# A change to a kernel

A Trainium2 kernel in raw Bass. Each change is traced through the code before it is run; then its result is given, and at the end why.

## The inputs

From the reference program:

~~~python
kernel_name = 'mk_adj_preln_d1_adj_r2_8ef8c2'
_drawn_inputs = setup_inputs
def setup_inputs(seed: int=0):
    np.random.seed(seed)
    _w = jnp.asarray
    def _rec_inputs():
        import jax
        import jax.numpy as jnp
        _gk = jax.random.key(seed)
        x = 7.22e-05 + 1 * jax.random.normal(jax.random.fold_in(_gk, 1), (32, 256, 128), jnp.float32)
        _a = jax.random.bernoulli(jax.random.fold_in(_gk, 2), 0.0078125, (32, 256, 256))
        _af = _a.astype(jnp.float32)
        adj = _af
        _nm = jnp.ones((32, 256), dtype=bool)
        nodemask = jnp.where(_nm, 1.0, 0.0).astype(jnp.float32)
        return (x, adj, nodemask)
    x, adj, nodemask = _rec_inputs()
    def _L0_gnn_setup():
        import jax, jax.numpy as jnp
        import numpy as np
        B, N, D, C, L = (64, 256, 128, 128, 5)
        EDGE_P = 0.02
        def _gru_cell(m, h, w_ih, w_hh, b_ih, b_hh):
            gi = m @ w_ih.T + b_ih
            gh = h @ w_hh.T + b_hh
            i_r, i_z, i_n = jnp.split(gi, 3, axis=-1)
            h_r, h_z, h_n = jnp.split(gh, 3, axis=-1)
            r = jax.nn.sigmoid(i_r + h_r)
            z = jax.nn.sigmoid(i_z + h_z)
            n = jnp.tanh(i_n + r * h_n)
            return (1.0 - z) * n + z * h
        key = jax.random.key(seed)
        ks = jax.random.split(key, 8)
        x = jax.random.normal(ks[0], (B, N, D), dtype=jnp.float32)
        adj = (jax.random.uniform(ks[1], (B, N, N)) < EDGE_P).astype(jnp.float32)
        mask = jnp.ones((B, N), dtype=jnp.float32)
        s = 1.0 / np.sqrt(C).astype(np.float32)
        weight = jax.random.uniform(ks[2], (L, C, C), minval=-s, maxval=s, dtype=jnp.float32)
        w_ih = jax.random.uniform(ks[3], (3 * C, C), minval=-s, maxval=s, dtype=jnp.float32)
        w_hh = jax.random.uniform(ks[4], (3 * C, C), minval=-s, maxval=s, dtype=jnp.float32)
        b_ih = jax.random.uniform(ks[5], (3 * C,), minval=-s, maxval=s, dtype=jnp.float32)
        b_hh = jax.random.uniform(ks[6], (3 * C,), minval=-s, maxval=s, dtype=jnp.float32)
        return dict(x=x, adj=adj, mask=mask, weight=weight, w_ih=w_ih, w_hh=w_hh, b_ih=b_ih, b_hh=b_hh)
    _L0_gnn_all = _L0_gnn_setup()
    _L0_gnn_in = {k: v for k, v in _L0_gnn_all.items() if k in ('weight', 'w_ih', 'w_hh', 'b_ih', 'b_hh')}
    del _L0_gnn_all
    return {'x': x, 'adj': adj, 'nodemask': nodemask, 'L0_gnn_weight': _L0_gnn_in['weight'], 'L0_gnn_w_ih': _L0_gnn_in['w_ih'], 'L0_gnn_w_hh': _L0_gnn_in['w_hh'], 'L0_gnn_b_ih': _L0_gnn_in['b_ih'], 'L0_gnn_b_hh': _L0_gnn_in['b_hh']}
def setup_inputs(seed=0):
    import zlib
    import numpy as np
    out = dict(_drawn_inputs(seed))
    spreads = {}
    factors = {}
    for name, (base, spread) in spreads.items():
        noise = np.random.default_rng([zlib.crc32(name.encode()), seed]).standard_normal(out[name].shape)
        drawn = base * np.exp(spread * noise) if base else spread * noise
        out[name] = jnp.asarray(drawn.astype(out[name].dtype))
    for name, factor in factors.items():
        out[name] = (out[name] * factor).astype(out[name].dtype)
    return out
~~~

## The kernel

This version passes the check below. Lines that stand in the diff are not repeated here, as marked.

~~~python
from contextlib import ExitStack
import concourse.bass as bass
from concourse import mybir
FP32 = mybir.dt.float32
FP16 = mybir.dt.float16
I32 = mybir.dt.int32
ALU = mybir.AluOpType
ACT = mybir.ActivationFunctionType
AX = mybir.AxisListType
B, N, D, L = 32, 256, 128, 5
G3 = 3 * D
PAIRS = B // 2
COLS = 2 * N
# ... lines 14 to 19 stand in the diff
S_A = 1.0 / 16.0
S_AGG = S_H * S_A
S_V = 2.0 ** 14
def gnn_program(nc, x, adj, nodemask, weight, w_ih, w_hh, b_ih, b_hh, out):
    x_v = x.rearrange("(t b) (k q) d -> t q (b k) d", b=2, q=128)
    adj_v = adj.rearrange("(t b) (k q) j -> t q (b k) j", b=2, q=128)
    out_v = out.rearrange("(t b) (k q) d -> t q (b k) d", b=2, q=128)
    mask_v = nodemask.rearrange("b (k q) -> (b k) q", q=128)
    ctx = ExitStack()
    with ctx:
        def sb(name, shape, dt):
            return ctx.enter_context(nc.sbuf_tensor(name, shape, dt))
        def pb(name, shape, dt=FP32):
            return ctx.enter_context(nc.psum_tensor(name, shape, dt))
        def sem(name):
            return ctx.enter_context(nc.semaphore(name))
# ... lines 36 to 42 stand in the diff
        ident = sb("ident", [128, 128], FP32)
        ident16 = sb("ident16", [128, 128], FP16)
        ones_row = sb("ones_row", [1, 128], FP32)
        minus_half = sb("minus_half", [128, CH], FP32)
        eps = sb("eps", [128, CH], FP32)
        rows = sb("rows", [70, 128], FP32)
        mask_t = sb("mask_t", [128, 2 * B], FP32)
        bias = sb("bias", [128, 6], FP32)
# ... lines 51 to 57 stand in the diff
        stats = [sb(f"stats{i}", [128, CH, 6], FP32) for i in range(2)]
        moments = [sb(f"moments{i}", [128, CH, 2], FP32) for i in range(2)]
        var_eps = [sb(f"var_eps{i}", [128, CH], FP32) for i in range(2)]
        rstd = [sb(f"rstd{i}", [128, CH], FP32) for i in range(2)]
        xn = [sb(f"xn{i}", [128, CH, D], FP32) for i in range(2)]
        agg = [sb(f"agg{i}", [128, 2, COLS], FP16) for i in range(2)]
        ru = [sb(f"ru{i}", [128, COLS], FP32) for i in range(2)]
# ... lines 65 to 77 stand in the diff
        y = [adj_in[i][:, 2:4, :].rearrange("p a c -> p (a c)") for i in range(2)]
        p_r = pb("p_r", [128, COLS])
        p_z = pb("p_z", [128, COLS])
# ... lines 81 to 93 stand in the diff
        s_ident = sem("ident_ready")
        s_ones = sem("ones_ready")
# ... lines 96 to 101 stand in the diff
        s_moments = sem("moments_ready")
        s_var = sem("var_eps_ready")
        s_rstd = sem("rstd_ready")
        s_xn = sem("xn_ready")
# ... lines 106 to 113 stand in the diff
        s_agglo = sem("agg_lo_ready")
        s_pr = sem("p_r_done")
        s_pz = sem("p_z_done")
        s_pin = sem("p_in_done")
        s_r = sem("r_ready")
        s_z = sem("z_ready")
        s_t = sem("t_ready")
        s_u = sem("u_ready")
        s_n = sem("n_ready")
        s_v = sem("v_own")
        s_zh = sem("zh_ready")
# ... lines 125 to 137 stand in the diff
            eng.wait_ge(s, count)
        def slot(s):
            return s % PAIRS if isinstance(s, int) else s & (PAIRS - 1)
# ... lines 141 to 156 stand in the diff
                for k in range(2):
                    step(i * 2 + k, LAST + 4 + k)
            for s in range(STEPS - 2, STEPS + 3):
                step(s, s)
        def first(k):
            return 0 <= k < PAIRS
        def inner(k):
            return 0 <= k < LAST
        def end(k):
            return LAST <= k < STEPS
        def real(k):
# ... lines 168 to 245 stand in the diff
                    wait(pe, s_ym, o)
                    for c in range(CH):
                        t = nc.tensor.transpose(p_x[:, c * 128:(c + 1) * 128],
# ... lines 249 to 279 stand in the diff
                    hi, lo = hT[:, slot(s), 0, :], hT[:, slot(s), 1, :]
                    ahi, alo = agg[k % 2][:, 0, :], agg[k % 2][:, 1, :]
                    def products(bank, gate, table, data, start, stop):
                        c = gate * D
                        nc.tensor.matmul(bank[:, :], table[:, 0, c:c + D], data[0], start=start, stop=False)
# ... lines 285 to 290 stand in the diff
                    products(p_r, 0, WT, (hi, lo), True, False)
                    wait(pe, s_agglo, s + 1)
                    products(p_r, 0, V, (ahi, alo), False, True).then_inc(s_pr, 1)
                    wait(pe, s_z, s)
                    products(p_z, 1, WT, (hi, lo), True, False)
                    products(p_z, 1, V, (ahi, alo), False, True).then_inc(s_pz, 1)
                    wait(pe, s_u, s)
                    products(p_in, 2, V, (ahi, alo), True, True).then_inc(s_pin, 1)
# ... lines 299 to 320 stand in the diff
                    nc.scalar.activation(hT[:, slot(o), 0, :], h[:, slot(o), :], ACT.Copy).then_inc(s_hi, 1)
# ... lines 322 to 333 stand in the diff
                if real(k + 1):
                    a = s + 1
# ... lines 336 to 349 stand in the diff
                    wait(act, s_pz, s + 1)
                    wait(act, s_hnew, s - 1)
                    nc.scalar.activation(z[k % 2][:, :], p_z[:, :], ACT.Sigmoid, bias=bias_z[:, :],
                                         scale=scales[:, 2:3]).then_inc(s_z, 1)
            run(act, step)
        @block.vector
        def _(dve):
            own = [0]
            def chained(ins):
# ... lines 359 to 436 stand in the diff
                if real(k - 1):
                    o, w = s - 1, (k - 1) % 2
                    wait(dve, s_n, o + 1)
                    nc.vector.scalar_tensor_tensor(n[w][:, :], z[w][:, :], 1.0, n[w][:, :],
                                                   ALU.subtract, ALU.mult).then_inc(s_v, 1)
                    wait(dve, s_v, o + 1)
                    wait(dve, s_zh, o + 1)
                    if end(k - 1):
                        wait(dve, s_ty, o - LAST - 1)
                        target = h_end[w]
                    else:
# ... lines 448 to 461 stand in the diff
                    nc.vector.tensor_tensor(agg[w][:, 1, :], p_agg[:, :], agg[w][:, 0, :], ALU.subtract
                                            ).then_inc(s_agglo, 1)
                if real(k):
                    if k == 0:
                        dve.wait_ge(s_bias, 2)
# ... lines 467 to 473 stand in the diff
            nc.gpsimd.memset(minus_half[:, :], -0.5)
            nc.gpsimd.memset(eps[:, :], EPS).then_inc(s_pool_own, 1)
            nc.gpsimd.memset(ident[:, :], 0.0).then_inc(s_pool_own, 1)
            pool.wait_ge(s_pool_own, 2)
            nc.gpsimd.affine_select(out=ident[:, :], in_=ident[:, :], compare_op=ALU.not_equal, fill=1.0, base=0,
                                    pattern=[[-1, 128]], channel_multiplier=1).then_inc(s_ident, 1)
# ... lines 480 to 487 stand in the diff
                    wait(pool, s_var, q + 1)
                    nc.gpsimd.tensor_tensor(rstd[w][:, :], var_eps[w][:, :], minus_half[:, :], ALU.pow
                                            ).then_inc(s_rstd, 1)
                if inner(k - 2):
                    o = s - 2
# ... lines 493 to 500 stand in the diff
                if end(k - 2):
                    o = s - 2 - LAST
                    w = k % 2
                    wait(pool, s_ym, o + 1)
                    nc.gpsimd.tensor_tensor(y[w], y[w], xs[:, slot(o), :, :].rearrange("p c d -> p (c d)"), ALU.add
                                            ).then_inc(s_y, 1)
                if real(k):
                    wait(pool, s_z, s + 1)
                    wait(pool, s_hnew, s - 1)
                    nc.gpsimd.tensor_tensor(zh[k % 2][:, :], z[k % 2][:, :], h[:, slot(s), :], ALU.mult
                                            ).then_inc(s_zh, 1)
            run(pool, step)
_INS = ["x", "adj", "nodemask", "L0_gnn_weight", "L0_gnn_w_ih", "L0_gnn_w_hh", "L0_gnn_b_ih", "L0_gnn_b_hh"]
def kernel(**inputs):
    import numpy as _np
    import concourse.bacc as _bacc
    from concourse import mybir as _mybir
    from concourse.bass_utils import run_bass_kernel_spmd as _run
    nc = _bacc.Bacc("TRN2", target_bir_lowering=False, num_devices=1)
    arrays, args = {}, []
    for name in _INS:
        a = _np.ascontiguousarray(inputs[name])
        arrays[f"in_{name}"] = a
        args.append(nc.dram_tensor(f"in_{name}", a.shape, _mybir.dt.from_np(a.dtype), kind="ExternalInput").ap())
    args.append(nc.dram_tensor("out_0", (B, N, D), FP32, kind="ExternalOutput").ap())
    gnn_program(nc, *args)
    return _run(nc, [arrays], core_ids=[0]).results[0]["out_0"]
~~~

## The check

Each version is built for the chip and then run in the instruction-level simulator with its race detector on. The run must end, and the outputs must be finite and agree with the reference within bounds. A version can fail by a data race, a semaphore race, a deadlock, NaN or inf, wrong values, a read of memory that it has not written, or a refusal by the build. The simulator fills memory that was never written with NaN and refuses most reads of bytes that still belong to an earlier tile. The race detector takes semaphore waits and drains, with what follows from them, as order. Queue order serves between TensorE's matmuls and transposes, except in the row-tile case below; on another engine it does not order a compute instruction's write after an earlier compute instruction's read, whatever the distance. It also counts as data races, when nothing orders them, two engines on one PSUM bank and 32-partition quadrant, reads included; two matmuls from different row tiles of one tiling mode into one bank and quadrant; and two Pool instructions in which different Q7 cores both read or both write the same 16 partitions, the cores being counted from each operand's start partition. A wait on an engine's compute instruction covers its earlier compute instructions. Most reads of SBUF or PSUM bytes last written under another tensor's name are refused, padding included.

## Change 1, to the kernel above

~~~diff
--- before.py
+++ after.py
@@ -14,6 +14,10 @@
 LOG_PAIRS = PAIRS.bit_length() - 1
 CH = COLS // 128
 STEPS = L * PAIRS
+PREP = 5
+RAW_PAIR = PREP + 3
+LOOP_END = (PAIRS - PREP) // 2 * 2
+X_GROUPS = [0, 2, PREP, PREP + 4, PAIRS]
 LAST = STEPS - PAIRS
 EPS = 1e-5
 S_H = 256.0
@@ -36,7 +40,7 @@
         xs = sb("xs", [128, PAIRS, CH, D], FP32)
         h = sb("h", [128, PAIRS, COLS], FP32)
         hT = sb("hT", [128, PAIRS, 2, COLS], FP16)
-        hN = sb("hN", [128, PAIRS, CH, 2, D], FP16)
+        hN = sb("hN", [128, PAIRS, 2, CH, D], FP16)
         A = sb("A", [128, PAIRS, CH, N], FP16)
         VT = sb("VT", [128, L, 2, G3], FP16)
         WT = sb("WT", [128, 2, G3], FP16)
@@ -51,7 +55,7 @@
         bias_r = sb("bias_r", [128, 1], FP32)
         bias_z = sb("bias_z", [128, 1], FP32)
         bias_hn = sb("bias_hn", [128, 1], FP32)
-        w_max = sb("w_max", [128, 2], FP32)
+        w_max = sb("w_max", [128, L + 2], FP32)
         top = sb("top", [1, 4], FP32)
         scales = sb("scales", [128, 3], FP32)
         adj_in = [sb(f"adj_in{i}", [128, CH, N], FP32) for i in range(2)]
@@ -65,13 +69,13 @@
         z = [sb(f"z{i}", [128, COLS], FP32) for i in range(2)]
         n = [sb(f"n{i}", [128, COLS], FP32) for i in range(2)]
         zh = [sb(f"zh{i}", [128, COLS], FP32) for i in range(2)]
-        raw = h[:, 8:PAIRS, :].rearrange("p a c -> p (a c)")
+        raw = h[:, RAW_PAIR:PAIRS, :].rearrange("p a c -> p (a c)")
         w_raw = raw[:, 0:640].rearrange("p (l e) -> p l e", l=L)
         ih_raw = raw[:, 640:1024].rearrange("p (g e) -> p g e", g=3)
         hh_raw = raw[:, 1024:1408].rearrange("p (g e) -> p g e", g=3)
         ihT = raw[:, 1408:1792]
         wlT = raw[:, 1792:2432].rearrange("p (l d) -> p l d", l=L)
-        raw2 = hT[:, 8:PAIRS, :, :].rearrange("p a t c -> p (a t c)").bitcast(FP32)
+        raw2 = hT[:, RAW_PAIR:PAIRS, :, :].rearrange("p a t c -> p (a t c)").bitcast(FP32)
         vf = raw2[:, 0:L * G3].rearrange("p (l f) -> p l f", l=L)
         wf = raw2[:, L * G3:(L + 1) * G3]
         h_end = [adj_in[i][:, 0:2, :].rearrange("p a c -> p (a c)") for i in range(2)]
@@ -81,13 +85,13 @@
         p_in = pb("p_in", [128, COLS])
         p_hn = pb("p_hn", [128, COLS])
         p_agg = pb("p_agg", [128, COLS])
-        p_tr = pb("p_tr", [128, CH, 2, D], FP16)
-        p_tp = pb("p_tp", [128, CH, 2, D], FP16)
         p_x = pb("p_x", [128, COLS])
-        v_banks = [p_r, p_z, p_in, p_agg, p_tr[:, :, :, :].rearrange("p c t d -> p (c t d)").bitcast(FP32)]
+        p_s0 = pb("p_s0", [128, COLS])
+        p_s1 = pb("p_s1", [128, COLS])
+        v_banks = [p_r, p_s0, p_agg, p_z, p_in]
         s_small_in = sem("small_in")
         s_w_in = [sem(f"w_in{i}") for i in range(3)]
-        s_x_in = [sem(f"x_in{i}") for i in range(2)]
+        s_x_in = [sem(f"x_in{i}") for i in range(4)]
         s_adj_in = [sem(f"adj_in_sem{i}") for i in range(2)]
         s_out = [sem(f"out_sent{i}") for i in range(2)]
         s_pool_own = sem("pool_own")
@@ -96,6 +100,7 @@
         s_dve_own = sem("dve_own")
         s_pe_setup = sem("pe_setup")
         s_setup_used = sem("setup_used")
+        s_whi = sem("weights_hi")
         s_weights = sem("weights_ready")
         s_bias = sem("bias_ready")
         s_stats_own = sem("stats_own")
@@ -106,8 +111,7 @@
         s_tx = sem("tx_done")
         s_h0hi = sem("h0_hi_ready")
         s_h0lo = sem("h0_lo_ready")
-        s_tp = sem("tp_done")
-        s_hn0 = sem("hn0_ready")
+        s_hn0 = [sem(f"hN0_ready{i}") for i in range(2)]
         s_a = sem("a_ready")
         s_agg = sem("agg_done")
         s_agghi = sem("agg_hi_ready")
@@ -125,13 +129,12 @@
         s_hnew = sem("h_new_ready")
         s_hi = sem("hi_ready")
         s_lo = sem("lo_ready")
-        s_tr = sem("tr_done")
-        s_hn = sem("hN_ready")
+        s_hn = [sem(f"hN_ready{i}") for i in range(2)]
         s_ty = sem("ty_done")
         s_ym = sem("y_masked")
         s_y = sem("y_ready")
         block = ctx.enter_context(nc.Block())
-        OWN_MAX, OWN_TOP, OWN_SCALES = 4, 9, 10
+        OWN_MAX, OWN_TOP = 4, 9
         def wait(eng, s, count):
             if isinstance(count, int) and count <= 0:
                 return
@@ -141,16 +144,16 @@
         def half(s):
             return s >> 1
         def run(eng, step):
-            for s in range(-4, 4):
+            for s in range(-PREP, 4):
                 step(s, s)
-            with eng.Fori(2, 6) as i:
+            with eng.Fori(2, LOOP_END // 2) as i:
                 for k in range(2):
                     step(i * 2 + k, 4 + k)
-            for s in range(12, 16):
+            for s in range(LOOP_END, PAIRS):
                 step(s, s)
-            with eng.Fori(8, LAST // 2) as i:
+            with eng.Fori(PAIRS // 2, LAST // 2) as i:
                 for k in range(2):
-                    step(i * 2 + k, 16 + k)
+                    step(i * 2 + k, PAIRS + k)
             for s in range(LAST, LAST + 4):
                 step(s, s)
             with eng.Fori(LAST // 2 + 2, STEPS // 2 - 1) as i:
@@ -168,78 +171,81 @@
             return 0 <= k < STEPS
         @block.sync
         def _(sp):
+            def load_x(g):
+                pairs = slice(X_GROUPS[g], X_GROUPS[g + 1])
+                sp.dma_start(xs[:, pairs, :, :].rearrange("q t c d -> q (t c) d"),
+                             x_v[pairs].rearrange("t q c d -> q (t c) d")
+                             ).then_inc(s_x_in[g], 16)
             sp.dma_start(ih_raw, w_ih.rearrange("(g f) e -> f g e", g=3)).then_inc(s_w_in[0], 16)
             sp.dma_start(w_raw, weight.rearrange("l d e -> d l e")).then_inc(s_w_in[2], 16)
-            sp.dma_start(hh_raw, w_hh.rearrange("(g f) e -> f g e", g=3)).then_inc(s_w_in[1], 16)
-            def load(q, k):
-                pair = nc.s_assert_within(q, 0, PAIRS - 1, skip_runtime_bounds_check_because="the loop ends there")
-                wait(sp, s_moments, q - 1)
-                sp.dma_start(xs[:, pair, :, :], x_v[pair]).then_inc(s_x_in[k % 2], 16)
-                wait(sp, s_a, q - 1)
-                sp.dma_start(adj_in[k % 2][:, :, :], adj_v[pair]).then_inc(s_adj_in[k % 2], 16)
-            for q in range(2):
-                load(q, q)
-            with sp.Fori(1, PAIRS // 2) as i:
-                for k in range(2):
-                    load(i * 2 + k, k)
-            def store(o, k):
-                pair = nc.s_assert_within(o, 0, PAIRS - 1, skip_runtime_bounds_check_because="the loop ends there")
-                wait(sp, s_y, o + 1)
-                sp.dma_start(out_v[pair], y[k % 2].rearrange("p (c d) -> p c d", c=CH)).then_inc(s_out[k % 2], 16)
-            with sp.Fori(0, PAIRS // 2) as i:
-                for k in range(2):
-                    store(i * 2 + k, k)
-            for k in range(2):
-                sp.wait_ge(s_out[k], 16 * (PAIRS // 2))
+            load_x(0)
+            def pair_of(q):
+                return nc.s_assert_within(q, 0, PAIRS - 1, skip_runtime_bounds_check_because="the loops end there")
+            def step(s, k):
+                if k == -PREP + 1:
+                    load_x(1)
+                if k in (-2, 0):
+                    load_x(2 + (k == 0))
+                if first(k + PREP - 2):
+                    q, w = s + PREP - 2, (k + PREP - 2) % 2
+                    wait(sp, s_h0lo, q + 1)
+                    sp.dma_start_transpose(hN[:, slot(q), :, :, :].rearrange("p t c d -> p (t c) d"),
+                                           hT[:, slot(q), :, :].rearrange("p t c -> p (t c)")
+                                           ).then_inc(s_hn0[w], 16)
+                if inner(k - 2):
+                    o = s - 2
+                    wait(sp, s_lo, o + 1)
+                    sp.dma_start_transpose(hN[:, slot(o), :, :, :].rearrange("p t c d -> p (t c) d"),
+                                           hT[:, slot(o), :, :].rearrange("p t c -> p (t c)")
+                                           ).then_inc(s_hn[k % 2], 16)
+                if first(k + PREP + 1):
+                    q, w = s + PREP + 1, (k + PREP + 1) % 2
+                    wait(sp, s_a, q - 1)
+                    sp.dma_start(adj_in[w][:, :, :], adj_v[pair_of(q)]).then_inc(s_adj_in[w], 16)
+                if end(k - 2):
+                    o = s - 2 - LAST
+                    wait(sp, s_y, o + 1)
+                    sp.dma_start(out_v[pair_of(o)], y[k % 2].rearrange("p (c d) -> p c d", c=CH)
+                                 ).then_inc(s_out[k % 2], 16)
+            sp.dma_start(adj_in[0][:, :, :], adj_v[0]).then_inc(s_adj_in[0], 16)
+            run(sp, step)
+            for w in range(2):
+                sp.wait_ge(s_out[w], 16 * (PAIRS // 2))
         @block.tensor
         def _(pe):
-            pe.wait_ge(s_ident, 2)
-            pe.wait_ge(s_w_in[0], 16)
-            for g in range(3):
-                t = nc.tensor.transpose(p_r[:, g * D:(g + 1) * D], ih_raw[:, g, :], ident[:, :])
-            t.then_inc(s_pe_setup, 1)
-            pe.wait_ge(s_w_in[2], 16)
-            for l in range(L):
-                bank = p_z if l < 4 else p_in
-                c = (l % 4) * D
-                t = nc.tensor.transpose(bank[:, c:c + D], w_raw[:, l, :], ident[:, :])
-            t.then_inc(s_pe_setup, 1)
-            pe.wait_ge(s_w_in[1], 16)
-            for g in range(3):
-                t = nc.tensor.transpose(p_hn[:, g * D:(g + 1) * D], hh_raw[:, g, :], ident[:, :])
-            t.then_inc(s_pe_setup, 1)
-            pe.wait_ge(s_small_in, 48)
-            nc.tensor.transpose(p_x[:, 0:70], rows[:, :], ident[0:70, 0:70]).then_inc(s_pe_setup, 1)
-            pe.wait_ge(s_setup_used, 2)
-            for l in range(L):
-                nc.tensor.matmul(v_banks[l][:, 0:G3], wlT[:, l, :], ihT[:, :], start=True, stop=True
-                                 ).then_inc(s_pe_setup, 1)
-            pe.wait_ge(s_dve_own, OWN_MAX)
-            nc.tensor.transpose(p_hn[0:1, 384:512], w_max[:, 0:1], ident[:, :]).then_inc(s_pe_setup, 1)
-            pe.wait_ge(s_ones, 1)
-            pe.wait_ge(s_dve_own, OWN_TOP)
-            nc.tensor.matmul(p_hn[:, 384:387], ones_row[0:1, :], top[0:1, 0:3], start=True, stop=True
-                             ).then_inc(s_pe_setup, 1)
+            def setup(k):
+                if k == -PREP:
+                    pe.wait_ge(s_ident, 1)
+                    pe.wait_ge(s_w_in[0], 16)
+                    for g in range(3):
+                        t = nc.tensor.transpose(p_s0[:, g * D:(g + 1) * D], ih_raw[:, g, :], ident[:, :])
+                    t.then_inc(s_pe_setup, 1)
+                    pe.wait_ge(s_w_in[2], 16)
+                    for l in range(L):
+                        bank = p_z if l < 4 else p_in
+                        c = (l % 4) * D
+                        t = nc.tensor.transpose(bank[:, c:c + D], w_raw[:, l, :], ident[:, :])
+                    t.then_inc(s_pe_setup, 1)
+                    pe.wait_ge(s_w_in[1], 16)
+                    for g in range(3):
+                        t = nc.tensor.transpose(p_s1[:, g * D:(g + 1) * D], hh_raw[:, g, :], ident[:, :])
+                    t.then_inc(s_pe_setup, 1)
+                    pe.wait_ge(s_small_in, 48)
+                    nc.tensor.transpose(p_hn[:, 0:70], rows[:, :], ident[0:70, 0:70]).then_inc(s_pe_setup, 1)
+                    pe.wait_ge(s_setup_used, 2)
+                    for l in range(L):
+                        nc.tensor.matmul(v_banks[l][:, 0:G3], wlT[:, l, :], ihT[:, :], start=True, stop=True
+                                         ).then_inc(s_pe_setup, 1)
+                if k == -PREP + 2:
+                    pe.wait_ge(s_dve_own, OWN_MAX)
+                    nc.tensor.transpose(p_s1[0:1, 384:512], w_max[:, L + 1:L + 2], ident[:, :]
+                                        ).then_inc(s_pe_setup, 1)
+                    pe.wait_ge(s_ones, 1)
+                    pe.wait_ge(s_dve_own, OWN_TOP)
+                    nc.tensor.matmul(p_s1[:, 384:387], ones_row[0:1, :], top[0:1, 0:3], start=True, stop=True
+                                     ).then_inc(s_pe_setup, 1)
             def step(s, k):
-                if first(k + 3):
-                    q = s + 3
-                    wait(pe, s_xn, q + 1)
-                    wait(pe, s_h0hi, q)
-                    if k + 3 == 0:
-                        pe.wait_ge(s_bias, 1)
-                    for c in range(CH):
-                        t = nc.tensor.transpose(p_x[:, c * 128:(c + 1) * 128], xn[(k + 3) % 2][:, c, :], ident[:, :])
-                    t.then_inc(s_tx, 1)
-                if inner(k - 3):
-                    o = s - 3
-                    wait(pe, s_hi, o + 1)
-                    wait(pe, s_lo, o + 1)
-                    wait(pe, s_hn, o)
-                    for c in range(CH):
-                        for part in range(2):
-                            t = nc.tensor.transpose(p_tr[:, c, part, :], hT[:, slot(o), part, c * 128:(c + 1) * 128],
-                                                    ident16[:, :])
-                    t.then_inc(s_tr, 1)
+                setup(k)
                 if end(k - 2):
                     o = s - 2 - LAST
                     wait(pe, s_hnew, o + LAST + 1)
@@ -249,31 +255,29 @@
                                                 h_end[k % 2][:, c * 128:(c + 1) * 128], ident[:, :])
                     t.then_inc(s_ty, 1)
                 if real(k + 1):
-                    a = s + 1
+                    a, w = s + 1, (k + 1) % 2
                     if first(k + 1):
-                        wait(pe, s_hn0, a + 1)
+                        wait(pe, s_hn0[w], 16 * (half(a) + 1))
                         wait(pe, s_a, a + 1)
                         if k + 1 == 0:
-                            pe.wait_ge(s_weights, 1)
+                            pe.wait_ge(s_setup_used, 7)
                     else:
-                        wait(pe, s_hn, a + 1 - PAIRS)
+                        wait(pe, s_hn[w], 16 * (half(a) + 1 - PAIRS // 2))
                     wait(pe, s_agglo, a)
                     for b in range(2):
                         for m in range(4):
-                            half, part = m // 2, m % 2
-                            t = nc.tensor.matmul(p_agg[:, b * N:(b + 1) * N], hN[:, slot(a), 2 * b + half, part, :],
-                                                 A[:, slot(a), 2 * b + half, :], start=(m == 0), stop=(m == 3))
+                            hf, part = m // 2, m % 2
+                            t = nc.tensor.matmul(p_agg[:, b * N:(b + 1) * N], hN[:, slot(a), part, 2 * b + hf, :],
+                                                 A[:, slot(a), 2 * b + hf, :], start=(m == 0), stop=(m == 3))
                     t.then_inc(s_agg, 1)
-                if first(k + 2):
-                    q = s + 2
-                    wait(pe, s_h0hi, q + 1)
-                    wait(pe, s_h0lo, q + 1)
-                    wait(pe, s_hn0, q)
+                if first(k + PREP - 1):
+                    q = s + PREP - 1
+                    wait(pe, s_xn, q + 1)
+                    wait(pe, s_h0hi, q)
                     for c in range(CH):
-                        for part in range(2):
-                            t = nc.tensor.transpose(p_tp[:, c, part, :], hT[:, slot(q), part, c * 128:(c + 1) * 128],
-                                                    ident16[:, :])
-                    t.then_inc(s_tp, 1)
+                        t = nc.tensor.transpose(p_x[:, c * 128:(c + 1) * 128], xn[(k + PREP - 1) % 2][:, c, :],
+                                                ident[:, :])
+                    t.then_inc(s_tx, 1)
                 if real(k):
                     middle = PAIRS <= k < LAST
                     layer = (s >> LOG_PAIRS) if middle else k // PAIRS
@@ -285,6 +289,10 @@
                         nc.tensor.matmul(bank[:, :], table[:, 0, c:c + D], data[1], start=False, stop=False)
                         return nc.tensor.matmul(bank[:, :], table[:, 1, c:c + D], data[0], start=False, stop=stop)
                     V = VT[:, layer, :, :]
+                    if k == 0:
+                        pe.wait_ge(s_weights, 1)
+                    if k == PAIRS:
+                        pe.wait_ge(s_weights, 2)
                     wait(pe, s_t, s)
                     products(p_hn, 2, WT, (hi, lo), True, True)
                     wait(pe, s_r, s)
@@ -299,22 +307,33 @@
             run(pe, step)
         @block.scalar
         def _(act):
-            act.dma_start(rows[0:64, :], mask_v).then_inc(s_small_in, 16)
-            act.dma_start(rows[64:67, :], b_ih.rearrange("(g f) -> g f", g=3)).then_inc(s_small_in, 16)
-            act.dma_start(rows[67:70, :], b_hh.rearrange("(g f) -> g f", g=3)).then_inc(s_small_in, 16)
-            act.wait_ge(s_pe_setup, 1)
-            nc.scalar.activation(ihT[:, :], p_r[:, 0:G3], ACT.Copy).then_inc(s_setup_used, 1)
-            act.wait_ge(s_pe_setup, 2)
-            nc.scalar.activation(wlT[:, 0:4, :].rearrange("p l d -> p (l d)"), p_z[:, :], ACT.Copy)
-            nc.scalar.activation(wlT[:, 4, :], p_in[:, 0:D], ACT.Copy).then_inc(s_setup_used, 1)
-            for l in range(L):
-                act.wait_ge(s_pe_setup, 5 + l)
-                nc.scalar.activation(vf[:, l, :], v_banks[l][:, 0:G3], ACT.Copy).then_inc(s_setup_used, 1)
-            act.wait_ge(s_dve_own, OWN_SCALES)
-            act.wait_ge(s_setup_used, 7)
-            nc.scalar.activation(VT[:, :, 0, :], vf[:, :, :], ACT.Copy, scale=scales[:, 0:1])
-            nc.scalar.activation(WT[:, 0, :], wf[:, :], ACT.Copy, scale=scales[:, 1:2]).then_inc(s_setup_used, 1)
+            def setup(k):
+                if k == -PREP:
+                    act.dma_start(hh_raw, w_hh.rearrange("(g f) e -> f g e", g=3)).then_inc(s_w_in[1], 16)
+                    act.dma_start(rows[0:64, :], mask_v).then_inc(s_small_in, 16)
+                    act.dma_start(rows[64:67, :], b_ih.rearrange("(g f) -> g f", g=3)).then_inc(s_small_in, 16)
+                    act.dma_start(rows[67:70, :], b_hh.rearrange("(g f) -> g f", g=3)).then_inc(s_small_in, 16)
+                    act.wait_ge(s_pe_setup, 1)
+                    nc.scalar.activation(ihT[:, :], p_s0[:, 0:G3], ACT.Copy).then_inc(s_setup_used, 1)
+                    act.wait_ge(s_pe_setup, 2)
+                    nc.scalar.activation(wlT[:, 0:4, :].rearrange("p l d -> p (l d)"), p_z[:, :], ACT.Copy)
+                    nc.scalar.activation(wlT[:, 4, :], p_in[:, 0:D], ACT.Copy).then_inc(s_setup_used, 1)
+                    for l in range(L):
+                        act.wait_ge(s_pe_setup, 5 + l)
+                        nc.scalar.activation(vf[:, l, :], v_banks[l][:, 0:G3], ACT.Copy).then_inc(s_setup_used, 1)
+                if k == -PREP + 3:
+                    act.wait_ge(s_bias, 2)
+                    nc.scalar.activation(WT[:, 0, :], wf[:, :], ACT.Copy, scale=scales[:, 1:2])
+                    act.wait_ge(s_setup_used, 7)
+                    nc.scalar.activation(VT[:, 0, 0, :], vf[:, 0, :], ACT.Copy, scale=scales[:, 0:1]
+                                         ).then_inc(s_whi, 1)
+                if k == 0:
+                    nc.scalar.activation(VT[:, 1:L, 0, :], vf[:, 1:L, :], ACT.Copy, scale=scales[:, 0:1]
+                                         ).then_inc(s_whi, 1)
+                if k + PREP - 1 == RAW_PAIR:
+                    act.wait_ge(s_weights, 2)
             def step(s, k):
+                setup(k)
                 if inner(k - 2):
                     o = s - 2
                     wait(act, s_hnew, o + 1)
@@ -322,12 +341,10 @@
                 if real(k - 1):
                     o = s - 1
                     wait(act, s_u, o + 1)
-                    if k == 1:
-                        act.wait_ge(s_bias, 2)
                     nc.scalar.activation(n[(k - 1) % 2][:, :], ru[(k - 1) % 2][:, :], ACT.Tanh,
                                          bias=bias[:, 2:3], scale=scales[:, 2:3]).then_inc(s_n, 1)
-                if first(k + 3):
-                    q = s + 3
+                if first(k + PREP - 1):
+                    q = s + PREP - 1
                     wait(act, s_tx, q + 1)
                     nc.scalar.activation(h[:, slot(q), :], p_x[:, :], ACT.Relu, scale=S_H)
                     nc.scalar.activation(hT[:, slot(q), 0, :], p_x[:, :], ACT.Relu, scale=S_H).then_inc(s_h0hi, 1)
@@ -336,14 +353,8 @@
                     wait(act, s_agg, a + 1)
                     wait(act, s_pin, a - 1)
                     nc.scalar.activation(agg[(k + 1) % 2][:, 0, :], p_agg[:, :], ACT.Copy).then_inc(s_agghi, 1)
-                if first(k + 2):
-                    q = s + 2
-                    wait(act, s_tp, q + 1)
-                    nc.scalar.activation(hN[:, slot(q), :, :, :], p_tp[:, :, :, :], ACT.Copy).then_inc(s_hn0, 1)
                 if real(k):
                     wait(act, s_pr, s + 1)
-                    if k == 0:
-                        act.wait_ge(s_bias, 2)
                     wait(act, s_n, s - 1)
                     nc.scalar.activation(ru[k % 2][:, :], p_r[:, :], ACT.Sigmoid, bias=bias_r[:, :],
                                          scale=scales[:, 2:3]).then_inc(s_r, 1)
@@ -359,78 +370,91 @@
                 own[0] += 1
                 ins.then_inc(s_dve_own, 1)
                 dve.wait_ge(s_dve_own, own[0])
-            def setup():
-                nc.vector.memset(ones_row[:, :], 1.0).then_inc(s_ones, 1)
-                dve.wait_ge(s_pe_setup, 3)
-                nc.vector.tensor_copy(wf[:, :], p_hn[:, 0:G3]).then_inc(s_dve_own, 1)
-                own[0] += 1
-                dve.wait_ge(s_pe_setup, 4)
-                nc.vector.tensor_scalar(mask_t[:, :], p_x[:, 0:64], 1.0 / S_H, None, ALU.mult)
-                chained(nc.vector.tensor_copy(bias[:, :], p_x[:, 64:70]))
-                nc.vector.tensor_tensor(bias_r[:, :], bias[:, 0:1], bias[:, 3:4], ALU.add)
-                nc.vector.tensor_tensor(bias_z[:, :], bias[:, 1:2], bias[:, 4:5], ALU.add).then_inc(s_bias, 1)
-                dve.wait_ge(s_setup_used, 7)
-                nc.vector.tensor_reduce(w_max[:, 0:1], vf[:, :, :], AX.XY, ALU.max, apply_absolute_value=True)
-                chained(nc.vector.tensor_reduce(w_max[:, 1:2], wf[:, :], AX.X, ALU.max, apply_absolute_value=True))
-                chained(nc.vector.tensor_tensor(w_max[:, 0:1], w_max[:, 0:1], w_max[:, 1:2], ALU.max))
-                assert own[0] == OWN_MAX
-                dve.wait_ge(s_pe_setup, 10)
-                chained(nc.vector.tensor_reduce(top[:, 3:4], p_hn[0:1, 384:512], AX.X, ALU.max))
-                chained(nc.vector.tensor_scalar(top[:, 3:4].bitcast(I32), top[:, 3:4].bitcast(I32), 0x7F800000, None,
-                                                ALU.bitwise_and))
-                chained(nc.vector.tensor_scalar(top[:, 3:4], top[:, 3:4], 2.0 ** -60, 2.0 ** 100, ALU.max, ALU.min))
-                chained(nc.vector.reciprocal(top[:, 0:1], top[:, 3:4]))
-                nc.vector.tensor_scalar(top[:, 2:3], top[:, 3:4], 1.0 / (S_V * S_AGG), None, ALU.mult)
-                nc.vector.tensor_scalar(top[:, 1:2], top[:, 0:1], S_V * S_AGG / S_H, None, ALU.mult)
-                chained(nc.vector.tensor_scalar(top[:, 0:1], top[:, 0:1], S_V, None, ALU.mult))
-                assert own[0] == OWN_TOP
-                dve.wait_ge(s_pe_setup, 11)
-                chained(nc.vector.tensor_copy(scales[:, :], p_hn[:, 384:387]))
-                assert own[0] == OWN_SCALES
-                nc.vector.tensor_scalar(bias_hn[:, :], bias[:, 5:6], scales[:, 0:1], S_AGG, ALU.mult, ALU.mult
-                                        ).then_inc(s_bias, 1)
-                dve.wait_ge(s_setup_used, 8)
-                nc.vector.scalar_tensor_tensor(VT[:, :, 1, :], vf[:, :, :], scales[:, 0:1], VT[:, :, 0, :],
-                                               ALU.mult, ALU.subtract)
-                nc.vector.scalar_tensor_tensor(WT[:, 1, :], wf[:, :], scales[:, 1:2], WT[:, 0, :],
-                                               ALU.mult, ALU.subtract).then_inc(s_weights, 1)
+            def setup(k):
+                if k == -PREP:
+                    nc.vector.memset(ones_row[:, :], 1.0).then_inc(s_ones, 1)
+                if k == -PREP + 1:
+                    dve.wait_ge(s_pe_setup, 3)
+                    nc.vector.tensor_copy(wf[:, :], p_s1[:, 0:G3]).then_inc(s_dve_own, 1)
+                    own[0] += 1
+                    dve.wait_ge(s_pe_setup, 4)
+                    nc.vector.tensor_scalar(mask_t[:, :], p_hn[:, 0:64], 1.0 / S_H, None, ALU.mult)
+                    chained(nc.vector.tensor_copy(bias[:, :], p_hn[:, 64:70]))
+                    nc.vector.tensor_tensor(bias_r[:, :], bias[:, 0:1], bias[:, 3:4], ALU.add)
+                    nc.vector.tensor_tensor(bias_z[:, :], bias[:, 1:2], bias[:, 4:5], ALU.add).then_inc(s_bias, 1)
+                    nc.vector.tensor_reduce(w_max[:, L:L + 1], wf[:, :], AX.X, ALU.max, apply_absolute_value=True)
+                if k == -PREP + 2:
+                    for l in range(L):
+                        dve.wait_ge(s_setup_used, 3 + l)
+                        t = nc.vector.tensor_reduce(w_max[:, l:l + 1], vf[:, l, :], AX.X, ALU.max,
+                                                    apply_absolute_value=True)
+                    chained(t)
+                    chained(nc.vector.tensor_reduce(w_max[:, L + 1:L + 2], w_max[:, 0:L + 1], AX.X, ALU.max))
+                    assert own[0] == OWN_MAX
+                    dve.wait_ge(s_pe_setup, 10)
+                    chained(nc.vector.tensor_reduce(top[:, 3:4], p_s1[0:1, 384:512], AX.X, ALU.max))
+                    chained(nc.vector.tensor_scalar(top[:, 3:4].bitcast(I32), top[:, 3:4].bitcast(I32), 0x7F800000,
+                                                    None, ALU.bitwise_and))
+                    chained(nc.vector.tensor_scalar(top[:, 3:4], top[:, 3:4], 2.0 ** -60, 2.0 ** 100,
+                                                    ALU.max, ALU.min))
+                    chained(nc.vector.reciprocal(top[:, 0:1], top[:, 3:4]))
+                    nc.vector.tensor_scalar(top[:, 2:3], top[:, 3:4], 1.0 / (S_V * S_AGG), None, ALU.mult)
+                    nc.vector.tensor_scalar(top[:, 1:2], top[:, 0:1], S_V * S_AGG / S_H, None, ALU.mult)
+                    chained(nc.vector.tensor_scalar(top[:, 0:1], top[:, 0:1], S_V, None, ALU.mult))
+                    assert own[0] == OWN_TOP
+                    dve.wait_ge(s_pe_setup, 11)
+                    chained(nc.vector.tensor_copy(scales[:, :], p_s1[:, 384:387]))
+                    nc.vector.tensor_scalar(bias_hn[:, :], bias[:, 5:6], scales[:, 0:1], S_AGG, ALU.mult, ALU.mult
+                                            ).then_inc(s_bias, 1)
+                if k == -PREP + 3:
+                    dve.wait_ge(s_whi, 1)
+                    nc.vector.scalar_tensor_tensor(WT[:, 1, :], wf[:, :], scales[:, 1:2], WT[:, 0, :],
+                                                   ALU.mult, ALU.subtract)
+                    nc.vector.scalar_tensor_tensor(VT[:, 0, 1, :], vf[:, 0, :], scales[:, 0:1], VT[:, 0, 0, :],
+                                                   ALU.mult, ALU.subtract).then_inc(s_weights, 1)
+                if k == 1:
+                    dve.wait_ge(s_whi, 2)
+                    nc.vector.scalar_tensor_tensor(VT[:, 1:L, 1, :], vf[:, 1:L, :], scales[:, 0:1], VT[:, 1:L, 0, :],
+                                                   ALU.mult, ALU.subtract).then_inc(s_weights, 1)
             def step(s, k):
+                setup(k)
                 if real(k - 1):
                     o, w = s - 1, (k - 1) % 2
                     wait(dve, s_pin, o + 1)
                     wait(dve, s_t, o + 1)
                     nc.vector.tensor_tensor(ru[w][:, :], ru[w][:, :], p_in[:, :], ALU.add).then_inc(s_u, 1)
-                if first(k + 4):
-                    q, w = s + 4, (k + 4) % 2
-                    dve.wait_ge(s_x_in[w], 16 * (half(q) + 1))
+                if first(k + PREP):
+                    q, w = s + PREP, (k + PREP) % 2
+                    group = max(g for g in range(4) if X_GROUPS[g] <= k + PREP)
+                    dve.wait_ge(s_x_in[group], 16)
                     for c in range(CH):
                         t = nc.vector.bn_stats(stats[w][:, c, :], xs[:, slot(q), c, :])
                     t.then_inc(s_stats_own, 1)
-                if inner(k - 3):
-                    o = s - 3
-                    wait(dve, s_tr, o + 1)
-                    nc.vector.tensor_copy(hN[:, slot(o), :, :, :], p_tr[:, :, :, :]).then_inc(s_hn, 1)
                 if end(k - 2):
-                    o = s - 2 - LAST
-                    w = k % 2
+                    o, w = s - 2 - LAST, k % 2
                     wait(dve, s_ty, o + 1)
                     wait(dve, s_out[w], 16 * half(o))
-                    j = slot(o) * CH
                     nc.vector.tensor_tensor(y[w].rearrange("p (c d) -> p c d", c=CH),
                                             p_x[:, :].rearrange("p (c d) -> p c d", c=CH),
-                                            mask_t[:, bass.ds(j, CH)].unsqueeze(2).to_broadcast([128, CH, D]),
-                                            ALU.mult).then_inc(s_ym, 1)
-                if first(k + 3):
-                    q, w = s + 3, (k + 3) % 2
-                    dve.wait_ge(s_adj_in[w], 16 * (half(q) + 1))
-                    if first(k + 4):
+                                            mask_t[:, bass.ds(slot(o) * CH, CH)].unsqueeze(2)
+                                            .to_broadcast([128, CH, D]), ALU.mult).then_inc(s_ym, 1)
+                if first(k + PREP - 1):
+                    q, w = s + PREP - 1, (k + PREP - 1) % 2
+                    wait(dve, s_rstd, q + 1)
+                    wait(dve, s_tx, q - 1)
+                    for c in range(CH):
+                        t = nc.vector.tensor_scalar(xn[w][:, c, :], xs[:, slot(q), c, :], moments[w][:, c, 0:1],
+                                                    rstd[w][:, c:c + 1], ALU.subtract, ALU.mult)
+                    t.then_inc(s_xn, 1)
+                    wait(dve, s_adj_in[w], 16 * (half(q) + 1))
+                    if first(k + PREP):
                         wait(dve, s_stats_own, q + 2)
                     nc.vector.tensor_scalar(A[:, slot(q), :, :], adj_in[w][:, :, :], 0.0, S_A,
                                             ALU.not_equal, ALU.mult).then_inc(s_a, 1)
-                if first(k + 4):
-                    q, w = s + 4, (k + 4) % 2
-                    if k + 4 == 0:
-                        wait(dve, s_stats_own, 1)
+                if first(k + PREP):
+                    w = (k + PREP) % 2
+                    if k + PREP == 0:
+                        dve.wait_ge(s_stats_own, 1)
                     for c in range(CH):
                         t = nc.vector.bn_aggr(moments[w][:, c, :], stats[w][:, c, :])
                     t.then_inc(s_moments, 1)
@@ -448,14 +472,6 @@
                         target = h[:, slot(o), :]
                     nc.vector.scalar_tensor_tensor(target, n[w][:, :], -S_H, zh[w][:, :],
                                                    ALU.mult, ALU.add).then_inc(s_hnew, 1)
-                if first(k + 4):
-                    q, w = s + 4, (k + 4) % 2
-                    wait(dve, s_rstd, q + 1)
-                    wait(dve, s_tx, q - 1)
-                    for c in range(CH):
-                        t = nc.vector.tensor_scalar(xn[w][:, c, :], xs[:, slot(q), c, :], moments[w][:, c, 0:1],
-                                                    rstd[w][:, c:c + 1], ALU.subtract, ALU.mult)
-                    t.then_inc(s_xn, 1)
                 if real(k + 1):
                     a, w = s + 1, (k + 1) % 2
                     wait(dve, s_agghi, a + 1)
@@ -467,7 +483,6 @@
                     wait(dve, s_r, s + 1)
                     nc.vector.scalar_tensor_tensor(ru[k % 2][:, :], p_hn[:, :], bias_hn[:, :], ru[k % 2][:, :],
                                                    ALU.add, ALU.mult).then_inc(s_t, 1)
-            setup()
             run(dve, step)
         @block.gpsimd
         def _(pool):
@@ -480,8 +495,8 @@
             pool.wait_ge(s_ident, 1)
             nc.gpsimd.tensor_copy(ident16[:, :], ident[:, :]).then_inc(s_ident, 1)
             def step(s, k):
-                if first(k + 4):
-                    q, w = s + 4, (k + 4) % 2
+                if first(k + PREP):
+                    q, w = s + PREP, (k + PREP) % 2
                     wait(pool, s_moments, q + 1)
                     nc.gpsimd.tensor_tensor(var_eps[w][:, :], moments[w][:, :, 1], eps[:, :], ALU.add
                                             ).then_inc(s_var, 1)
@@ -493,8 +508,8 @@
                     wait(pool, s_hi, o + 1)
                     nc.gpsimd.tensor_tensor(hT[:, slot(o), 1, :], h[:, slot(o), :], hT[:, slot(o), 0, :],
                                             ALU.subtract).then_inc(s_lo, 1)
-                if first(k + 3):
-                    q = s + 3
+                if first(k + PREP - 1):
+                    q = s + PREP - 1
                     wait(pool, s_h0hi, q + 1)
                     nc.gpsimd.tensor_tensor(hT[:, slot(q), 1, :], h[:, slot(q), :], hT[:, slot(q), 0, :],
                                             ALU.subtract).then_inc(s_h0lo, 1)
~~~

### Trace

1. The diff, in order.
 - Constants: PREP=5, RAW_PAIR=8, LOOP_END=10, X_GROUPS=[0,2,5,9,16].
 - `hN` becomes [pair, part, chunk, D]; `w_max` widens to 7 columns; `raw`/`raw2` start at RAW_PAIR.
 - PSUM: `p_tr`/`p_tp` go; `p_s0`/`p_s1` come; `v_banks` is reassigned.
 - Semaphores: four `s_x_in`, a new `s_whi`, two each of `s_hn0` and `s_hn`; `s_tp`/`s_tr` go.
 - `run` has a longer prologue.
 - sync: grouped x loads, DMA transposes hT→hN, adjacency loads and stores in one step stream.
 - tensor: setup moved into steps; PE transposes of hT removed; new hN indices.
 - scalar: the hN copy removed; weights split in two.
 - vector: setup spread over steps; the xn computation moved.
 - gpsimd: prefetch offsets.

2. Loop bounds. The prologue runs s=-5..3. `Fori(2, 5)` runs s=4..9 with k=4,5, then 10..15. Statistics for q=s+5 cover 0..8, 9..14, then 15 at s=10. Adjacency q=s+6 covers 1..9, then 10..15 at s=4..9, and pair 0 is loaded before `run`. Groups: k+5=8 picks group 2 (pairs 5..8); k+5=9,10 picks group 3 (pairs 9..15). Every pair is covered once, by its own group.

3. PSUM. Eight [128,512] fp32 tensors take all eight banks. `p_s0` holds ih transposes until `s_setup_used` 1; the V matmuls wait for 2, which also frees `p_z`/`p_in`. `p_agg` holds V layer 2, and the first aggregation waits `s_setup_used` 7. `p_hn` is read by DVE before `s_bias`, and the first gate matmul waits `s_weights` 1, which is later. In `p_s1`, DVE's wf copy counts among OWN_MAX, so the w_max transpose follows it; the ones matmul waits OWN_TOP. Two engines never meet unordered in these banks.

4. Do the setup counts agree? `own`: wf 1, bias 2, layer maxima 3, total 4 = OWN_MAX; then top 5, mask 6, clamp 7, reciprocal 8, scale 9 = OWN_TOP. `s_pe_setup`: 1..4, 5..9, 10, 11. `w_max[:, L]` is covered by the chained wait at 3. Scalar's removed `s_bias` 2 waits in steps are replaced by the one at k=-2, and the activations that use biases come later. They agree.

5. Could spread setup deadlock? DVE k=-4 needs `s_pe_setup` 4, given at PE k=-5. DVE k=-3 needs `s_setup_used` 7 from scalar k=-5 and then 10, 11 from PE k=-3, which needs only `s_xn` 1 (DVE k=-4) before it. On sync, `load_x(2)` follows waits on `s_h0lo` 1 and `s_a` 2, met at k=-4 and -3; DVE needs that group only at k=0. No cycle appears.

6. Do the raw weights survive? Scalar writes pair 8 of h and hT at k+4=8, so k=4, after `act.wait_ge(s_weights, 2)`, which DVE gives at k=1 after its last read of `vf`. In the loop this wait repeats harmlessly. PE takes `VT` layers 1.. only at k=16 after the same count.

7. Moved xn: can `bn_aggr` for pair q+2 overwrite `moments[w]` while xn of q still reads it? xn of q is in step q-4 and the aggregation of q+2 in step q-3. Before it, that step waits `s_stats_own` q+3, an increment issued after xn of q; a wait on an engine's compute instruction covers its earlier compute instructions. Pool's read is covered by `s_rstd`. Closed.

8. Layout of hN. The transpose of hT [128 d, 1024] gives 8 blocks: block (t c) holds node c*128+p on partition p. The matmul reads `hN[:, slot(a), part, 2*b+hf, :]`, nodes by D, against `A[..., 2*b+hf, :]`. fp16 from a sync queue into SBUF meets the Trainium skill's DMA page, and all transposes share one stream.

9. Overwriting hN: `s_lo` o+1 follows `s_hi`, `s_hnew`, the gates, `s_agglo` and `s_agg` for the same pair, so the older matmul reads are done.

10. Completion counts of the transposes. For q even, sync does `.then_inc(s_hn0[w], 16)` with w=0 for q=0, 2, 4. PE waits `s_hn0[0]` for 16*(half(a)+1): 16 for a=0 at k=-1, 32 for a=2 at k=1. Can q=2 be in flight before q=0 has landed? q=0 is issued at sync k=-3, q=2 at k=-1 after `s_h0lo` 3. That comes from Pool k=-2, from `s_h0hi` 3, from `s_tx` 3 at PE k=-2. PE first waits on any `s_hn0` at k=-1, after that. The adjacency waits on `s_a` at sync k=-3 and -2 come from DVE conversion, which reads no hN. So nothing makes q=2 wait for q=0.

11. Therefore `s_hn0[0] >= 16` can be met by part of q=0's increments and part of q=2's. The Trainium skill's DMA page says exactly this of two DMAs in flight on one semaphore: engines finish independently, and completion is not FIFO per issuing engine. Issue from one queue therefore supplies no order between the completions of these two transposes. In the middle: q=a+2 needs `s_tx` a+3 from PE step a-2, while PE waits for a only in step a-1; the same gap.

12. `s_hn` is wider still. o=0 is issued at step 2, o=2 at step 4, o=4 at step 6, all on `s_hn[0]`. The first reader is PE at k=15 (a=16), waiting 16. By then several more same-parity transposes may be in flight, with no `s_hn` wait between them.

13. Do neighbours share this fault? `s_adj_in[w]`: load q waits `s_a` q-1, which follows the conversion of q-2 that waited on its load. `s_out[w]`: store o+2 follows `s_ym`, after DVE waited `s_out` for o. `s_small_in` is awaited only at its full 48. These do not share the fault; only the transposes do.

14. Ranking. Steps 10 to 12 show waits that different unordered increments can meet, first at `s_hn0[0]` with pairs 0 and 2. A stale hN read on the PE is the same fault seen as data, so a data race is the second possibility. The remaining uncertainty is whether the detector takes transposes of one queue as completing in order. The forecast is a semaphore race.

Verdict before the run: it fails with a semaphore race (chance of passing: 35 in 100).

### Result

The version failed with a semaphore race.

~~~text
SemaphoreRace: SP (I-70) increments semaphore 129:hN0_ready0 from 16 to 32 and is not ordered after PE (I-326)'s wait for it >= 16, which can be met by SP (I-61) (incremented it to 16) and also by this update: on hardware the wait may pass after either.
~~~

## Why change 1 failed

Another version passed the same check. Against the failing version:

~~~diff
--- before.py
+++ after.py
@@ -179,6 +179,11 @@
             sp.dma_start(ih_raw, w_ih.rearrange("(g f) e -> f g e", g=3)).then_inc(s_w_in[0], 16)
             sp.dma_start(w_raw, weight.rearrange("l d e -> d l e")).then_inc(s_w_in[2], 16)
             load_x(0)
+            def slot_of(s):
+                if isinstance(s, int):
+                    return slot(s)
+                return nc.s_assert_within(s - (s >> LOG_PAIRS) * PAIRS, 0, PAIRS - 1,
+                                          skip_runtime_bounds_check_because="it is s modulo PAIRS")
             def pair_of(q):
                 return nc.s_assert_within(q, 0, PAIRS - 1, skip_runtime_bounds_check_because="the loops end there")
             def step(s, k):
@@ -189,14 +194,16 @@
                 if first(k + PREP - 2):
                     q, w = s + PREP - 2, (k + PREP - 2) % 2
                     wait(sp, s_h0lo, q + 1)
-                    sp.dma_start_transpose(hN[:, slot(q), :, :, :].rearrange("p t c d -> p (t c) d"),
-                                           hT[:, slot(q), :, :].rearrange("p t c -> p (t c)")
+                    wait(sp, s_hn0[w], 16 * half(q))
+                    sp.dma_start_transpose(hN[:, pair_of(q), :, :, :].rearrange("p t c d -> p (t c) d"),
+                                           hT[:, pair_of(q), :, :].rearrange("p t c -> p (t c)")
                                            ).then_inc(s_hn0[w], 16)
                 if inner(k - 2):
                     o = s - 2
                     wait(sp, s_lo, o + 1)
-                    sp.dma_start_transpose(hN[:, slot(o), :, :, :].rearrange("p t c d -> p (t c) d"),
-                                           hT[:, slot(o), :, :].rearrange("p t c -> p (t c)")
+                    wait(sp, s_hn[k % 2], 16 * half(o))
+                    sp.dma_start_transpose(hN[:, slot_of(o), :, :, :].rearrange("p t c d -> p (t c) d"),
+                                           hT[:, slot_of(o), :, :].rearrange("p t c -> p (t c)")
                                            ).then_inc(s_hn[k % 2], 16)
                 if first(k + PREP + 1):
                     q, w = s + PREP + 1, (k + PREP + 1) % 2
@@ -262,7 +269,7 @@
                         if k + 1 == 0:
                             pe.wait_ge(s_setup_used, 7)
                     else:
-                        wait(pe, s_hn[w], 16 * (half(a) + 1 - PAIRS // 2))
+                        wait(pe, s_hn[w], 16 * (half(a - PAIRS) + 1))
                     wait(pe, s_agglo, a)
                     for b in range(2):
                         for m in range(4):
~~~

The change moves hN production from TensorE transposes with ScalarE and VectorE copies to sync-queue transposes; those of the first pass end in `.then_inc(s_hn0[w], 16)`. Pairs 0 and 2 share `s_hn0[0]`.

Sync issues pair 0 at k=-3 and pair 2 at k=-1, after `wait(sp, s_h0lo, q + 1)` with count 3. That count comes through Pool and ScalarE from `s_tx` 3, which PE gives at k=-2. PE's `wait(pe, s_hn0[w], 16 * (half(a) + 1))` for 16 stands in k=-1. Nothing orders the second transpose after the first's completion or after PE's wait.

The message names this case: I-70 takes `hN0_ready0` from 16 to 32, I-61 took it to 16, and I-326 waits for 16. On this semaphore only pair 2's transpose goes from 16 to 32 and only the first aggregation waits for 16, so these are pair 2, pair 0 and the first aggregation.

The repair line is `wait(sp, s_hn0[w], 16 * half(q))`. Pair 2 now issues only after 16 is reached, so 16 means that pair 0 landed. `wait(sp, s_hn[k % 2], 16 * half(o))` closes the same gap on `s_hn`. The other changed lines, `pair_of`, `slot_of` and PE's rewritten `s_hn` count, give the same slots and the same count as before.

The rule is in the message and in the Trainium skill's DMA page: two DMAs in flight on one semaphore can fill a count before the first has landed. A chip could therefore feed incomplete hN to a matmul (not run).

The trace in hindsight. The forecast was right. Step 10 decided it: it found no wait making pair 2 follow pair 0, and step 11 gave the DMA rule. The message settles step 14's doubt: issue from one queue does not order the increments for the check. The `s_hn` gap of step 12 and the stale hN read of step 14 were not reached by this run; the passing version closes both with its two added sync waits. No deciding line was left out.

To carry over. When engine copies become DMAs that share a semaphore by parity, check that each DMA's issue is ordered after the full count of the previous one on that semaphore, or after the wait for that count; order between the issues alone does not make the count belong to the earlier DMA.
